# A change to a kernel

A Trainium2 kernel in raw Bass. Each change is traced through the code before it is run; then its result is given, and at the end why.

## The inputs

From the reference program:

~~~python
kernel_name = 'mk_flamingo_gated_d2_seqx_r4_350b77'
~~~

The reference program's inputs, by name, type and shape:

~~~text
x: float32 [8, 112, 256]
ctx_1024: float32 [8, 375, 256]
g_xattn: float32 [2]
g_ffn: float32 [2]
L0_xattn_gamma_x: float32 [256]
L0_xattn_beta_x: float32 [256]
L0_xattn_gamma_l: float32 [256]
L0_xattn_beta_l: float32 [256]
L0_xattn_Wq: float32 [256, 512]
L0_xattn_Wkv: float32 [256, 1024]
L0_xattn_Wo: float32 [512, 256]
L0_ffn_gate_w: float32 [256, 8]
L0_ffn_bias: float32 [8]
L0_ffn_up_w: float32 [8, 256, 1024]
L0_ffn_up_b: float32 [8, 1024]
L0_ffn_down_w: float32 [8, 1024, 256]
L0_ffn_down_b: float32 [8, 256]
L0_ffn_sw_up: float32 [256, 1024]
L0_ffn_sb_up: float32 [1024]
L0_ffn_sw_down: float32 [1024, 256]
L0_ffn_sb_down: float32 [256]
L1_xattn_Wq: float32 [256, 256]
L1_xattn_bq: float32 [256]
L1_xattn_Wk: float32 [256, 256]
L1_xattn_bk: float32 [256]
L1_xattn_Wv: float32 [256, 256]
L1_xattn_bv: float32 [256]
L1_xattn_Wo: float32 [256, 256]
L1_xattn_bo: float32 [256]
L1_ffn_sim_matrix: float32 [256, 16]
L1_ffn_gates: float32 [16]
L1_ffn_q_proj: float32 [16, 256, 64]
L1_ffn_k_proj: float32 [16, 256, 64]
L1_ffn_v_proj: float32 [16, 256, 64]
L1_ffn_o_proj: float32 [16, 64, 256]
~~~

## The kernel

This version passes the check below. Parts that the changes do not touch are left out, as marked.

~~~python
from contextlib import ExitStack
import numpy as np
import concourse.bass as bass
from concourse import mybir
F32 = mybir.dt.float32
F32R = mybir.dt.float32r
ALU = mybir.AluOpType
ACT = mybir.ActivationFunctionType
AX = mybir.AxisListType.X
P = 128
B, TQ, D = 8, 112, 256
TK = 375
TOK = B * TQ
KC = D // P
CR = TK // 3
H0, DH0 = 8, 64
NK0 = TK + TQ
KP0 = 122
NKP0 = 4 * KP0
E0, FF = 8, 1024
FM = FF // P
SLOT = P
NTILE = (2 * TOK - E0) // SLOT + E0
H1, DH1 = 16, 16
E1, DH2 = 16, 64
EPS = 1e-5
def positive(v):
    return not isinstance(v, int) or v > 0
def hold(eng, waits_seen):
    eng.sem_inc(waits_seen, 1)
def build(nc, a, out, xs, ys):
    ctx = ExitStack()
    with ctx:
        def sb(name, shape, dt=F32):
            return ctx.enter_context(nc.sbuf_tensor(name, shape, dt))
        def sem(name):
            return ctx.enter_context(nc.semaphore(name))
        ps = ctx.enter_context(nc.psum_tensor("ps", [P, 8, 512], F32))
# ... lines 39 to 51 left out
        OT = sb("OT", [P, 4, TOK])
# ... lines 53 to 62 left out
        wbuf0 = sb("wbuf0", [P, 2 * FM * D])
# ... lines 64 to 73 left out
        before = sb("before", [TQ, TQ])
# ... lines 75 to 89 left out
        b1 = sb("b1", [P, 2, KC])
        bv = sb("bv", [P, D])
        bo = sb("bo", [P, D])
        simm = sb("simm", [P, KC, E1])
        simsq = sb("simsq", [P, KC, E1])
        gates = sb("gates", [P, E1])
        sgate = sb("sgate", [P, E1])
        rw = sb("rw", [TQ, B, E1])
        st6c = sb("st6c", [CR, 3, 6])
        mvc = sb("mvc", [CR, 3, 2])
        vepsc = sb("vepsc", [CR, 3])
        rstdc = sb("rstdc", [CR, 3])
        n2 = sb("n2", [TQ, B + E1])
        rn2 = sb("rn2", [TQ, B + E1])
        gs = sb("gs", [TQ, 6, B])
        am = sb("am", [TQ, 4])
        ARENA = 27648
        arena = sb("arena", [P, ARENA])
        def layout(start, *shapes):
            views, at = [], start
            for shape in shapes:
                n = int(np.prod(shape[1:]))
                names = " ".join("abcd"[:len(shape) - 1])
                v = arena[0:shape[0], at:at + n].rearrange(
                    f"p ({names}) -> p {names}", **dict(zip("abcd", shape[1:])))
                views.append(v)
                at += n
            assert at <= ARENA, at
            return views
        (wq, wkv, wo, cx_0, cx_1, hat_0, hat_1, kvin_0, kvin_1, kaug_0, kaug_1, v_0, v_1, qa_0, qa_1, probs, pT,
         ) = layout(0, [P, KC, H0, P], [P, KC, 1024], [P, 4, D], [CR, 3, D], [CR, 3, D],
                    [CR, 3, D], [CR, 3, D], [P, KC, NKP0], [P, KC, NKP0], [P, H0, NKP0], [P, H0, NKP0],
                    [KP0, 4, 512], [KP0, 4, 512], [P, H0, TQ], [P, H0, TQ], [TQ, 4, NKP0], [KP0, 4, 4 * TQ])
        cx, hat, kvin, kaug = (cx_0, cx_1), (hat_0, hat_1), (kvin_0, kvin_1), (kaug_0, kaug_1)
        v0, qaug = (v_0, v_1), (qa_0, qa_1)
        (cy_0, cy_1, ctxT_0, ctxT_1, kT_0, kT_1, vm_0, vm_1, qt, qm_0, qm_1, probs1, pT1,
         ) = layout(0, [CR, 3, D], [CR, 3, D], [P, KC, TK], [P, KC, TK], [P, KC, TK], [P, KC, TK],
                    [CR, 3, H1, 32], [CR, 3, H1, 32], [P, KC, TQ], [P, H1, TQ], [P, H1, TQ],
                    [TQ, 4, TK], [CR, 2, 3 * TQ])
        cy, ctxT, kT = (cy_0, cy_1), (ctxT_0, ctxT_1), (kT_0, kT_1)
        vm, qm = (vm_0, vm_1), (qm_0, qm_1)
        (wqkv, wo1) = layout(ARENA - 6144 - 2048, [P, KC, E1, 3 * DH2], [P, E1 * DH2 // P, D])
        (mixT, xsq, xb_0, xb_1, qkv, mix0, mix1, qkT, scm, pr2, pT2, att, mixed, g1,
         ) = layout(0, [P, 8, TOK], [P, KC, TOK], [P, KC, TQ], [P, KC, TQ], [TQ, 2, 192], [TQ, 192], [TQ, 192],
                    [DH2, 2, TQ], [TQ, TQ], [TQ, TQ], [TQ, TQ], [TQ, DH2], [TQ, E1, DH2], [TQ, 16, B * E1])
        xb = (xb_0, xb_1)
        (wd, wu_0, wu_1, wu_2, wdc_0, wdc_1) = layout(
            0, [P, E0, FM * D], [P, KC, FF], [P, KC, FF], [P, KC, FF], [P, FM, D], [P, FM, D])
        wu, wdc = (wu_0, wu_1, wu_2), (wdc_0, wdc_1)
        sw_u = wbuf0[:, 0:FM * D].rearrange("p (c n) -> p c n", c=KC)
        sw_d = wbuf0[:, FM * D:2 * FM * D].rearrange("p (m n) -> p m n", m=FM)
        got = wbuf0[0:TQ, :].rearrange("p (k n) -> p k n", k=2 * B)
        flat = OT[:, :, :].rearrange("p c q -> p (c q)")
        hs = flat[:, 0:16 * TQ].rearrange("p (k n) -> p k n", k=4)
        he = flat[:, 0:2048].rearrange("p (k m n) -> p k m n", k=2, m=FM)
        xg = flat[:, 2048:2816].rearrange("p (k n) -> p k n", k=3)
        xgT = flat[:, 2816:3328].rearrange("p (k c n) -> p k c n", k=2, c=KC)
        s_const, s_x, s_w0, s_small, s_w1, s_wF = (sem(n) for n in (
            "consts_loaded", "x_loaded", "w_l0_loaded", "small_loaded", "w_l1_loaded", "w_l1ffn_loaded"))
        s_cx = [sem("ctx_loaded_even"), sem("ctx_loaded_odd")]
        s_fill = sem("constants_made")
        s_seen = sem("waits_seen")
        s_tanh = sem("gates_tanh")
        s_stat, s_rstd, s_xn = sem("stats_done"), sem("rstd_done"), sem("xn_done")
        s_xt, s_xte = sem("xn_transposed"), sem("xnT_ready")
        s_op = sem("outproj_done")
# ... lines 156 to 158 left out
        def ring(tag):
            return {n: sem(f"{tag}_{n}") for n in (
                "t1", "q", "k", "v", "t1e", "qe", "ke", "ve", "s", "max", "exp", "rinv",
                "norm", "pt", "pte", "pv", "ote")}
# ... lines 163 to 192 left out
        def _(sp):
            def ctx_load(n, dst, p):
                sp.dma_start(dst[p], a["ctx"][n, :, :].rearrange("(p t) d -> p t d", t=3)).then_inc(s_cx[p], 16)
            sp.dma_start(x[:, :, :], a["x"].rearrange("b q d -> q b d")).then_inc(s_x, 16)
            ctx_load(0, cx, 0)
# ... lines 198 to 220 left out
            ]
            for dst, src in small:
                sp.dma_start(dst, src).then_inc(s_small, 16)
            assert len(small) == N_SMALL
            sp.dma_start(sw_u, a["sw_up"].rearrange("(c p) n -> p c n", p=P)).then_inc(s_shw, 16)
# ... lines 226 to 228 left out
            with sp.Fori(0, 3) as i:
                for p in (0, 1):
                    sp.wait_ge(s_hat, i * 2 + p + 1)
                    ctx_load(i * 2 + p + 2, cx, p)
            sp.wait_ge(s_fill, N_FILL)
            for k in range(3):
                sp.dma_start(xs[k * B * TQ:(k + 1) * B * TQ, :].rearrange("(t p) d -> p t d", p=TQ), acc[:, :, :])\
# ... lines 236 to 240 left out
            def e_up_load(i):
                if i >= 3:
                    sp.wait_ge(s_eup, 2 * (i - 3) + 2)
                e = sp.value_load(owni[0:1, i:i + 1], min_val=0, max_val=E0 - 1)
                sp.dma_start(wu[i % 3], a["up_w"][bass.ds(e, 1), :, :].rearrange("a (c p) n -> p (a c) n", p=P))\
                  .then_inc(s_wu[i % 3], 16)
            def e_rows_load(i):
                if i >= 3:
                    sp.wait_ge(s_xgt, i - 2)
                sp.dma_start(xg[:, i % 3, :], xs[i * SLOT:(i + 1) * SLOT, :]).then_inc(s_xg[i % 3], 16)
            sp.wait_ge(s_own, 1)
            e_up_load(0)
            e_up_load(1)
            sp.wait_ge(s_scat, 16 * 2 * B)
            e_rows_load(0)
            e_rows_load(1)
            for i in range(NTILE):
                if i + 2 < NTILE:
                    e_up_load(i + 2)
                    e_rows_load(i + 2)
                if i:
                    sp.wait_ge(s_ye, i)
                    sp.dma_start(ys[(i - 1) * SLOT:i * SLOT, :], yo[:, (i - 1) % 2, :]).then_inc(s_yst[(i - 1) % 2], 16)
            sp.wait_ge(s_ye, NTILE)
            sp.dma_start(ys[(NTILE - 1) * SLOT:, :], yo[:, (NTILE - 1) % 2, :]).then_inc(s_yst[(NTILE - 1) % 2], 16)
            sp.wait_ge(s_edown, NTILE)
            ctx_load(0, cy, 0)
            ctx_load(1, cy, 1)
            sp.dma_start(wqkv, a["wqkv"].rearrange("(c p) e n -> p c e n", p=P)).then_inc(s_wF, 16)
            sp.dma_start(wo1, a["o_proj"].rearrange("(k p) n -> p k n", p=P)).then_inc(s_wF, 16)
            with sp.Fori(0, 3) as i:
                for p in (0, 1):
                    sp.wait_ge(L1["t1"], (i * 2 + p + 1) * KC)
                    ctx_load(i * 2 + p + 2, cy, p)
            for t in range(B):
                sp.wait_ge(s_y, t + 1)
                sp.dma_start(out[t, :, :], x[:, t, :]).then_inc(s_out, 16)
            sp.wait_ge(s_out, 16 * B)
        @block.gpsimd
        def _(pool):
            pool.memset(ones[:, :], 1.0).then_inc(s_fill, 1)
            pool.memset(mhalf[:, :], -0.5).then_inc(s_fill, 1)
            pool.memset(phalf[:, :], 0.5).then_inc(s_fill, 1)
            pool.memset(kvin_0[:, :, NK0:NKP0], 0.0).then_inc(s_fill, 1)
            pool.memset(kvin_1[:, :, NK0:NKP0], 0.0).then_inc(s_fill, 1)
            pool.memset(probs[:, :, NK0:NKP0], 0.0).then_inc(s_fill, 1)
            pool.memset(wtok[:, :, E0:E0 + 1], 1.0).then_inc(s_fill, 1)
            pool.memset(acc[:, :, :], 0.0).then_inc(s_fill, 1)
            pool.wait_ge(s_fill, N_FILL)
            chain = [0]
            def link(ins):
                chain[0] += 1
                ins.then_inc(s_link_p, 1)
                pool.wait_ge(s_link_p, chain[0])
            def tile_rstd(k):
                pool.wait_ge(s_stat, k + 1)
                link(pool.tensor_scalar(veps[:, :], mv[:, :, 1], EPS, None, ALU.add))
                pool.tensor_tensor(rstd[:, :], veps[:, :], mhalf[0:TQ, 0:B], ALU.pow).then_inc(s_rstd, 1)
            def ctx_norm(n, p, late=False):
# ... lines 300 to 302 left out
                pool.wait_ge(s_crstd, 2 * n + 1)
                pool.tensor_tensor(rstdc[:, :], vepsc[:, :], mhalf[0:CR, 0:3], ALU.pow).then_inc(s_crstd, 1)
                pool.wait_ge(s_crstd, 2 * n + 2)
                if positive(n - 1):
# ... lines 307 to 312 left out
            def latents(n, p):
                if positive(n - 1):
                    pool.wait_ge(L0["v"], (n - 1) * 4)
                pool.tensor_copy(kvin[p][:, :, TK:NK0], xnT[:, :, bass.ds(n * TQ, TQ)]).then_inc(s_lat, 1)
            ctx_norm(0, 0)
            tile_rstd(0)
# ... lines 319 to 327 left out
            tile_rstd(2)
            pool.wait_ge(s_zero, 16 * 3)
            pool.wait_ge(s_idx, 1)
            for k in range(2):
                for b in range(B):
                    pool.indirect_dma_start(
                        out=xs, out_offset=bass.IndirectOffsetOnAxis(ap=sloti[:, k * B + b:k * B + b + 1], axis=0),
                        in_=xn[:, b, :], in_offset=None).then_inc(s_scat, 16)
            pool.wait_ge(s_own, 1)
            for i in range(NTILE):
                if i >= 3:
                    pool.wait_ge(s_egelu, (i - 2) * FM)
                e8 = pool.value_load(owni[0:1, NTILE + i:NTILE + i + 1], min_val=0, max_val=(E0 - 1) * FM)
                pool.tensor_copy(bt[:, i % 3, :], upb[:, bass.ds(e8 + FM, FM)]).then_inc(s_bt, 1)
            pool.wait_ge(s_yst[0], 16 * ((NTILE + 1) // 2))
            pool.wait_ge(s_yst[1], 16 * (NTILE // 2))
            pool.wait_ge(s_down, 2 * FM)
            for b in range(B):
                for k in range(2):
                    pool.indirect_dma_start(
                        out=got[:, 2 * b + k, :], out_offset=None, in_=ys,
                        in_offset=bass.IndirectOffsetOnAxis(ap=sloti[:, k * B + b:k * B + b + 1], axis=0))\
                        .then_inc(s_got[b], 16)
            tile_rstd(3)
            pool.memset(vm_0[:, :, :, :], 0.0).then_inc(s_fill, 1)
            pool.memset(vm_1[:, :, :, :], 0.0).then_inc(s_fill, 1)
            tile_rstd(4)
            pool.wait_ge(s_gsum, 1)
            pool.tensor_tensor(rn2[:, :], n2[:, :], phalf[0:TQ, 0:B + E1], ALU.pow).then_inc(s_gpow, 1)
            def f_rows(n, p):
                if positive(n - 1):
                    pool.wait_ge(s_m, (n - 1) * 8)
                pool.tensor_copy(xb[p], xnT[:, :, bass.ds(n * TQ, TQ)]).then_inc(s_xb, 1)
            f_rows(0, 0)
            f_rows(1, 1)
            with pool.Fori(0, 3) as i:
                f_rows(i * 2 + 2, 0)
                f_rows(i * 2 + 3, 1)
        @block.scalar
        def _(act):
            def xnT_out(k, scale, bias):
                for t in range(B):
                    act.wait_ge(s_xt, k * B + t + 1)
                    for c in range(KC):
                        src = ps[:, t, c * TQ:(c + 1) * TQ]
                        dst = xnT[:, c, t * TQ:(t + 1) * TQ]
                        if scale is None:
                            ins = act.activation(dst, src, ACT.Copy)
                        else:
                            ins = act.activation(dst, src, ACT.Identity, scale=affine[:, scale, c:c + 1],
                                                 bias=affine[:, bias, c:c + 1])
                    ins.then_inc(s_xte, 1)
            act.wait_ge(s_const, 16 * N_CONST)
            def l0_t1(n, p):
                for c in range(KC):
                    act.wait_ge(L0["t1"], n * KC + c + 1)
                    if c == 0 and positive(n - 1):
                        act.wait_ge(L0["v"], (n - 1) * 4)
                    act.activation(kvin[p][:, c, 0:TK], ps[:, 5 + c, 0:TK], ACT.Identity,
                                   scale=affine[:, 0, c:c + 1], bias=affine[:, 1, c:c + 1]).then_inc(L0["t1e"], 1)
            def l0_q(n, p):
                for k in range(2):
                    act.wait_ge(L0["q"], n * 2 + k + 1)
                    if k == 0 and positive(n - 1):
                        act.wait_ge(L0["s"], (n - 1) * H0)
                    bank = (7, 5)[k]
                    act.activation(qaug[p][:, 4 * k:4 * k + 4, :].rearrange("p h q -> p (h q)"),
                                   ps[:, bank, 0:4 * TQ], ACT.Copy, scale=qsign[:, 0:1]).then_inc(L0["qe"], 1)
            def l0_v(n, p, j):
                act.wait_ge(L0["v"], n * 4 + j + 1)
                if j == 0 and positive(n - 1):
                    act.wait_ge(L0["pv"], (n - 1) * H0 // 2)
                act.activation(v0[p][:, j, :], ps[0:KP0, L0_BANK["v", j], :], ACT.Copy).then_inc(L0["ve"], 1)
            def l0_exp(n, h):
                g = n * H0 + h
                act.wait_ge(L0["max"], g + 1)
                if positive(g - 3):
                    act.wait_ge(L0["pt"], g - 3)
                act.activation(probs[:, h % 4, 0:NK0], ps[0:TQ, h % 2, 0:NK0], ACT.Exp, bias=negmax[0:TQ, h % 2:h % 2 + 1],
                               accum_out=rsum[0:TQ, h % 4:h % 4 + 1]).then_inc(L0["exp"], 1)
            def l0_pt(g):
                act.wait_ge(L0["pt"], g + 1)
                if g > 3:
                    act.wait_ge(L0["pv"], (g - 4) // 2 + 1)
                act.activation(pT[:, g % 4, :], ps[0:KP0, 2 + g % 2, 0:4 * TQ], ACT.Copy).then_inc(L0["pte"], 1)
            def l0_ot(n):
                act.wait_ge(L0["pv"], (n + 1) * H0 // 2)
                act.activation(OT[:, :, bass.ds(n * TQ, TQ)], ps[:, 4, 0:4 * TQ].rearrange("p (c q) -> p c q", c=4),
                               ACT.Copy).then_inc(L0["ote"], 1)
# ... lines 417 to 444 left out
            def sh_gelu(u):
                half, m = u // FM, u % FM
                act.wait_ge(s_up, u + 1)
                if u >= 4:
                    act.wait_ge(s_down, u - 3)
                act.activation(hs[:, u % 4, :], ps[:, u % 2, 0:4 * TQ], ACT.Gelu, bias=upb[:, m:m + 1]).then_inc(s_gelu, 1)
            act.wait_ge(s_rz, 1)
            act.activation(rt[:, 1, :], rt[:, 0, :], ACT.Exp, scale=-1.0).then_inc(s_rexp, 1)
# ... lines 453 to 462 left out
            for i in range(NTILE):
# ... lines 464 to 466 left out
                for m in range(FM):
                    if m % 4 == 0:
                        act.wait_ge(s_eup, 2 * i + m // 4 + 1)
                    act.activation(he[:, i % 2, m, :], ps[:, 2 * (i % 2) + m // 4, (m % 4) * SLOT:(m % 4 + 1) * SLOT],
                                   ACT.Gelu, bias=bt[:, i % 3, m:m + 1]).then_inc(s_egelu, 1)
            xnT_out(2, None, None)
            def l1_t1(n, p):
                for c in range(KC):
                    act.wait_ge(L1["t1"], n * KC + c + 1)
                    if c == 0 and positive(n - 1):
                        act.wait_ge(L1["v"], (n - 1) * 3)
                    act.activation(ctxT[p][:, c, :], ps[:, 5 + c, 0:TK], ACT.Copy).then_inc(L1["t1e"], 1)
            def l1_k(n, p):
                for c in range(KC):
                    act.wait_ge(L1["k"], n * KC + c + 1)
                    if c == 0 and positive(n - 1):
                        act.wait_ge(L1["s"], (n - 1) * H1)
                    act.activation(kT[p][:, c, :], ps[:, (6, 7)[c], 0:TK], ACT.Identity,
                                   bias=b1[:, 1, c:c + 1]).then_inc(L1["ke"], 1)
            def l1_exp(n, h):
                g = n * H1 + h
                act.wait_ge(L1["max"], g + 1)
                if positive(g - 3):
                    act.wait_ge(L1["pt"], g - 3)
                act.activation(probs1[:, h % 4, :], ps[0:TQ, h % 2, 0:TK], ACT.Exp, bias=negmax[0:TQ, h % 2:h % 2 + 1],
                               accum_out=rsum[0:TQ, h % 4:h % 4 + 1]).then_inc(L1["exp"], 1)
            def l1_pt(g, h):
                act.wait_ge(L1["pt"], g + 1)
                if positive(g - 1):
                    act.wait_ge(L1["pv"], g - 1)
                act.activation(pT1[:, h % 2, :], ps[0:CR, 2 + h % 2, 0:3 * TQ], ACT.Copy).then_inc(L1["pte"], 1)
            def l1_ot(n):
                act.wait_ge(L1["pv"], (n + 1) * H1)
                act.activation(OT[:, 0:KC, bass.ds(n * TQ, TQ)], ps[:, 4, 0:KC * TQ].rearrange("p (c q) -> p c q", c=KC),
                               ACT.Copy).then_inc(L1["ote"], 1)
            def l1_batch(n, p, nxt):
                for h in range(H1):
                    l1_exp(n, h)
                    if nxt and h == 2:
                        l1_t1(n + 1, 1 - p)
                    if nxt and h == 6:
                        l1_k(n + 1, 1 - p)
                    if h >= 2 or positive(n):
                        l1_pt(n * H1 + h - 2, (h - 2) % 16)
                    if h == 2 and positive(n):
                        l1_ot(n - 1)
# ... lines 513 to 528 left out
            def f_att(n, p, step):
# ... lines 530 to 533 left out
                if step == 2:
                    act.wait_ge(s_nm, n + 1)
                    act.activation(pr2, scm, ACT.Exp, bias=am[:, 0:1], accum_out=am[:, 1:2]).then_inc(s_ex, 1)
                if step == 4:
                    act.wait_ge(s_p2, n + 1)
# ... lines 539 to 548 left out
        def _(dve):
            chain = [0]
            def link(ins):
                chain[0] += 1
                ins.then_inc(s_link_v, 1)
                dve.wait_ge(s_link_v, chain[0])
            def ctx_stats(n, p):
                dve.wait_ge(s_cx[p], (n // 2 + 1) * 16 if isinstance(n, int) else n * 8 + (8 if p else 16))
                if positive(n):
                    dve.wait_ge(s_hat, n)
                for t in range(3):
                    ins = dve.bn_stats(st6c[:, t, :], cx[p][:, t, :])
                    ins.then_inc(s_cst, 1)
                dve.wait_ge(s_cst, n * 3 + 3)
                hold(dve, s_seen)
                for t in range(3):
                    ins = dve.bn_aggr(mvc[:, t, :], st6c[:, t, :])
                ins.then_inc(s_cstat, 1)
            def tile_stats(src):
                for t in range(B):
                    ins = dve.bn_stats(st6[:, t, :], src[:, t, :])
                link(ins)
                for t in range(B):
                    ins = dve.bn_aggr(mv[:, t, :], st6[:, t, :])
                ins.then_inc(s_stat, 1)
            def tile_norm(k, src, last=True):
                dve.wait_ge(s_rstd, k + 1)
                dve.wait_ge(s_stat, k + 1)
                for t in range(B):
                    ins = dve.tensor_scalar(xn[:, t, :], src[:, t, :], mv[:, t, 0:1], rstd[:, t:t + 1],
                                            ALU.subtract, ALU.mult)
                    if last:
                        ins.then_inc(s_xn, 1)
                if not last:
                    link(ins)
            def residual(k, g, bias):
                dve.wait_ge(s_tanh, 1)
                for t in range(B):
                    dve.wait_ge(s_op, k * B + t + 1)
                    src = ps[0:TQ, t, 0:D]
                    if bias is not None:
                        link(dve.tensor_tensor(xn[:, t, :], src, bias[0:TQ, :], ALU.add))
                        src = xn[:, t, :]
                    ins = dve.scalar_tensor_tensor(x[:, t, :], src, tgate[0:TQ, g:g + 1], x[:, t, :], ALU.mult, ALU.add)
                link(ins)
            dve.wait_ge(s_fill, N_FILL)
            ctx_stats(0, 0)
            dve.wait_ge(s_x, 16)
# ... lines 597 to 602 left out
            def l0_k(n, p, m):
                dve.wait_ge(L0["k"], n * 4 + m + 1)
                if m == 0 and positive(n - 1):
                    dve.wait_ge(L0["s"], (n - 1) * H0)
                bank = L0_BANK["k", m]
                for half in (0, 1):
                    src = ps[64 * half:64 * half + 64, bank, 0:NK0]
                    h = 2 * m + half
                    dve.tensor_tensor(kaug[p][0:64, h, 0:NK0], src, cos_t[64 * half:64 * half + 64, :], ALU.mult)
                    ins = dve.tensor_tensor(kaug[p][64:128, h, 0:NK0], src, sin_t[64 * half:64 * half + 64, :], ALU.mult)
                ins.then_inc(L0["ke"], 1)
            def softmax_max(L, g, h, n):
                dve.wait_ge(L["s"], g + 1)
                dve.tensor_reduce(negmax[0:TQ, h % 2:h % 2 + 1], ps[0:TQ, h % 2, 0:n], AX, ALU.max, negate=True)\
                   .then_inc(L["max"], 1)
            def softmax_norm(L, g, h, buf, n):
                dve.wait_ge(L["exp"], g + 1)
                r = h % 4
                dve.reciprocal(rinv[0:TQ, r:r + 1], rsum[0:TQ, r:r + 1]).then_inc(L["rinv"], 1)
                dve.wait_ge(L["rinv"], g + 1)
                dve.tensor_scalar(buf[:, r, 0:n], buf[:, r, 0:n], rinv[0:TQ, r:r + 1], None, ALU.mult)\
                   .then_inc(L["norm"], 1)
            def l0_batch(n, p, nxt, stats):
                for h in range(H0):
                    softmax_max(L0, n * H0 + h, h, NK0)
                    if nxt and h >= 4:
                        l0_k(n + 1, 1 - p, h - 4)
                    if h >= 1 or positive(n):
                        softmax_norm(L0, n * H0 + h - 1, (h - 1) % 8, probs, NKP0)
                    if stats and h == 2:
                        ctx_stats(n + 2, p)
# ... lines 634 to 641 left out
            def bc(v, n):
                return v.unsqueeze(2).broadcast_to([v.shape[0], v.shape[1], n])
            def bcm(v, m):
                return v.unsqueeze(1).broadcast_to([v.shape[0], m, v.shape[1]])
            def rv(k):
                return rt[:, k, :].rearrange("p (t e) -> p t e", t=B)
# ... lines 648 to 653 left out
            def first_largest(view, m, oh, work, iota_v, top, val, idx):
                link(dve.tensor_reduce(top, view, AX, ALU.max))
                link(dve.tensor_tensor(work, view, bc(top, m), ALU.is_lt))
                link(dve.tensor_scalar(work, work, 1000.0, None, ALU.mult))
                link(dve.tensor_tensor(work, work, iota_v, ALU.add))
                link(dve.tensor_reduce(idx, work, AX, ALU.min))
                link(dve.tensor_tensor(oh, work, bc(idx, m), ALU.is_equal))
# ... lines 661 to 695 left out
            def sh_take(half):
                dve.wait_ge(s_down, (half + 1) * FM)
                for k in range(2):
                    t = 4 * half + 2 * k
                    dve.tensor_copy(acc[:, t:t + 2, :].rearrange("p t d -> p (t d)"), ps[0:TQ, 2 + 2 * half + k, :])\
                       .then_inc(s_acc, 1)
            def e_rows(i):
                dve.wait_ge(s_xgt, i + 1)
                if i >= 2:
                    dve.wait_ge(s_eup, 2 * (i - 2) + 2)
                dve.tensor_copy(xgT[:, i % 2, :, :].rearrange("p c n -> p (c n)"), ps[:, 6 + i % 2, 0:KC * SLOT])\
                   .then_inc(s_xgte, 1)
            def e_down_w(i):
                if i >= 2:
                    dve.wait_ge(s_edown, i - 1)
                e = dve.value_load(owni[0:1, i:i + 1], min_val=0, max_val=E0 - 1)
                dve.tensor_copy(wdc[i % 2].rearrange("p m n -> p (m n)"),
                                wd[:, bass.ds(e, 1), :].rearrange("p a n -> p (a n)")).then_inc(s_wdc, 1)
            def e_take(i):
                dve.wait_ge(s_edown, i + 1)
                if i >= 2:
                    dve.wait_ge(s_yst[i % 2], 16 * (i // 2))
                dve.tensor_copy(yo[:, i % 2, :], ps[:, 4 + i % 2, 0:D]).then_inc(s_ye, 1)
# ... lines 719 to 738 left out
            link(dve.tensor_reduce(rs1[:, 0, :], acc[:, :, :], AX, ALU.max, apply_absolute_value=True))
            link(dve.tensor_scalar(rs1[:, 1, :], rs1[:, 0, :], 1e-6, None, ALU.add))
            link(dve.reciprocal(rs1[:, 2, :], rs1[:, 1, :]))
            link(dve.tensor_tensor(acc[:, :, :], acc[:, :, :], bc(rs1[:, 2, :], D), ALU.mult))
            link(dve.scalar_tensor_tensor(x[:, :, :], acc[:, :, :], tgate[0:TQ, 2:3], x[:, :, :], ALU.mult, ALU.add))
            tile_stats(x)
            tile_norm(3, x)
            def l1_q(n, p):
                for c in range(KC):
                    dve.wait_ge(L1["q"], n * KC + c + 1)
                    if positive(n):
                        dve.wait_ge(L1["qe"], n * KC)
                    dve.tensor_scalar(qt[:, c, :], ps[:, (7, 5)[c], 0:TQ], b1[:, 0, c:c + 1], 0.25,
                                      ALU.add, ALU.mult).then_inc(s_qt, 1)
                for c in range(KC):
                    dve.wait_ge(s_qt, n * KC + c + 1)
                    if c == 0 and positive(n - 1):
                        dve.wait_ge(L1["s"], (n - 1) * H1)
                    dve.tensor_tensor(qm[p][:, 8 * c:8 * c + 8, :], bcm(qt[:, c, :], 8), bc(headmask[:, :], TQ),
                                      ALU.mult).then_inc(L1["qe"], 1)
            def l1_v(n, p, j):
                dve.wait_ge(L1["v"], n * 3 + j + 1)
                if j == 0 and positive(n - 1):
                    dve.wait_ge(L1["pv"], (n - 1) * H1)
                src = ps[0:CR, (5, 6, 7)[j], 0:D].rearrange("p (g o d) -> p g o d", o=2, d=DH1)
                bias = bv[0:CR, :].rearrange("p (g o d) -> p g o d", o=2, d=DH1)
                dst = vm[p][:, j].rearrange("p (g o) d -> p g o d", o=2)
                for o in (0, 1):
                    ins = dve.tensor_tensor(dst[:, :, o, 16 * o:16 * o + 16], src[:, :, o, :], bias[:, :, o, :], ALU.add)
                ins.then_inc(L1["ve"], 1)
            def l1_batch(n, p, nxt):
                for h in range(H1):
                    softmax_max(L1, n * H1 + h, h, TK)
                    if nxt and h == 4:
                        l1_q(n + 1, 1 - p)
                    if nxt and h in (8, 10, 12):
                        l1_v(n + 1, 1 - p, (h - 8) // 2)
                    if h >= 1 or positive(n):
                        softmax_norm(L1, n * H1 + h - 1, (h - 1) % 16, probs1, TK)
            dve.wait_ge(s_fill, N_FILL + 2)
            l1_q(0, 0)
            for j in range(3):
                l1_v(0, 0, j)
            l1_batch(0, 0, True)
            with dve.Fori(0, 3) as i:
                l1_batch(i * 2 + 1, 1, True)
                l1_batch(i * 2 + 2, 0, True)
            l1_batch(7, 1, False)
            softmax_norm(L1, 8 * H1 - 1, 15, probs1, TK)
            residual(1, 1, bo)
            tile_stats(x)
            tile_norm(4, x)
            dve.wait_ge(s_gmm, 1)
            link(dve.tensor_copy(n2[:, 0:B], ps[0:TQ, 1, 0:B]))
            dve.tensor_copy(n2[:, B:], ps[0:TQ, 2, 0:E1]).then_inc(s_gsum, 1)
            dve.wait_ge(s_sge, 1)
            link(dve.tensor_scalar(sgate[:, :], sgate[:, :], 1.0, None, ALU.add))
# ... lines 796 to 799 left out
            def gv(k):
                return g1[:, k, :].rearrange("p (b e) -> p b e", b=B)
            link(dve.tensor_tensor(gv(0), ps[0:TQ, 0, 0:B * E1].rearrange("p (b e) -> p b e", b=B),
                                   bc(rn2[:, 0:B], E1), ALU.mult))
            link(dve.tensor_tensor(gv(0), gv(0), bcm(rn2[:, B:], B), ALU.mult))
            link(dve.tensor_tensor(gv(0), gv(0), bcm(gates[0:TQ, :], B), ALU.subtract))
            io16 = bcm(iota[0:TQ, :], B)
            first_largest(gv(0), E1, gv(4), gv(5), io16, gs[:, 0, :], None, gs[:, 1, :])
            link(dve.scalar_tensor_tensor(g1[:, 6, :], g1[:, 4, :], -8.0, g1[:, 0, :], ALU.mult, ALU.add))
            first_largest(gv(6), E1, gv(7), gv(8), io16, gs[:, 2, :], None, gs[:, 3, :])
            link(dve.tensor_tensor(g1[:, 9, :], g1[:, 4, :], g1[:, 7, :], ALU.add))
            link(dve.tensor_scalar(gs[:, 4, :], gs[:, 0, :], 0.0, None, ALU.is_le))
            link(dve.tensor_tensor(gv(9), gv(9), bc(gs[:, 4, :], E1), ALU.mult))
            link(dve.tensor_scalar(g1[:, 10, :], g1[:, 0, :], 0.0, None, ALU.is_gt))
            link(dve.tensor_tensor(g1[:, 9, :], g1[:, 9, :], g1[:, 10, :], ALU.add))
            link(dve.tensor_scalar(g1[:, 11, :], g1[:, 0, :], 0.0, None, ALU.max))
            link(dve.tensor_scalar(gs[:, 5, :], gs[:, 0, :], 0.0, None, ALU.max))
            dve.tensor_tensor(gv(1), gv(11), bc(gs[:, 5, :], E1), ALU.subtract).then_inc(s_gz, 1)
            dve.wait_ge(s_gexp, 1)
            link(dve.tensor_tensor(g1[:, 3, :], g1[:, 2, :], g1[:, 9, :], ALU.mult))
# ... lines 820 to 822 left out
            def rwe(n, e):
                return rw[:, bass.ds(n, 1), e:e + 1].rearrange("p a b -> p (a b)")
# ... lines 825 to 841 left out
            def f_att(n, p, step):
# ... lines 843 to 851 left out
                if step == 5:
                    dve.wait_ge(s_o, n + 1)
                    dve.wait_ge(s_ri, n + 1)
                    dve.tensor_scalar(att, ps[0:TQ, 7, 0:DH2], am[:, 2:3], None, ALU.mult).then_inc(s_att, 1)
                    dve.wait_ge(s_att, n + 1)
                    dve.tensor_tensor(mixed, bcm(att, E1),
# ... lines 858 to 877 left out
        def _(pe):
            def T(dst, src, k):
                return pe.transpose(dst, src, ident[0:k, 0:k])
            def xn_T(k, j):
                for t in range(B):
                    pe.wait_ge(s_xn, j * B + t + 1)
                    for c in range(KC):
                        ins = T(ps[:, t, c * TQ:(c + 1) * TQ], xn[:, t, c * P:(c + 1) * P], TQ)
                    ins.then_inc(s_xt, 1)
            pe.wait_ge(s_const, 16 * N_CONST)
            def l0_t1(n, p):
                pe.wait_ge(s_hat, n + 1)
                for c in range(KC):
                    l0_bank_free(n, "t1", c)
                    for t in range(3):
                        ins = T(ps[:, 5 + c, t * CR:(t + 1) * CR], hat[p][:, t, c * P:(c + 1) * P], CR)
                    ins.then_inc(L0["t1"], 1)
            def l0_bank_free(n, kind, j):
                evac, count, back = L0_PREV[kind, j]
                if positive(n - back + 1):
                    pe.wait_ge(L0[evac], (n - back) * L0_PER[evac] + count)
            def l0_q(n, p):
                pe.wait_ge(s_lat, n + 1)
                for k in range(2):
                    bank = L0_BANK["q", k]
                    l0_bank_free(n, "q", k)
                    for h in range(4):
                        for c in range(KC):
                            ins = pe.matmul(ps[:, bank, h * TQ:(h + 1) * TQ], wq[:, c, 4 * k + h, :],
                                            kvin[p][:, c, TK:NK0], start=(c == 0), stop=(c == KC - 1))
                    ins.then_inc(L0["q"], 1)
# ... lines 909 to 921 left out
            def l0_s(n, p, h):
                g = n * H0 + h
                if h == 0:
                    pe.wait_ge(L0["qe"], (n + 1) * 2)
                    pe.wait_ge(L0["ke"], (n + 1) * 4)
                if positive(g - 1):
                    pe.wait_ge(L0["exp"], g - 1)
                pe.matmul(ps[0:TQ, h % 2, 0:NK0], qaug[p][:, h, :], kaug[p][:, h, 0:NK0], start=True, stop=True)\
                  .then_inc(L0["s"], 1)
            def l0_pt(g, h):
                pe.wait_ge(L0["norm"], g + 1)
                if positive(g - 1):
                    pe.wait_ge(L0["pte"], g - 1)
                for j in range(4):
                    ins = T(ps[0:KP0, 2 + h % 2, j * TQ:(j + 1) * TQ], probs[:, h % 4, j * KP0:(j + 1) * KP0], TQ)
                ins.then_inc(L0["pt"], 1)
# ... lines 938 to 981 left out
            l0_pv(7, 6)
            def out_proj(wt, src, chunks, start_bank=0):
                for t in range(B):
                    for c in range(chunks):
                        ins = pe.matmul(ps[0:TQ, t, 0:D], src[:, c, t * TQ:(t + 1) * TQ], wt[:, c, :],
                                        start=(c == 0), stop=(c == chunks - 1))
                    ins.then_inc(s_op, 1)
# ... lines 989 to 1000 left out
            def sh_up(u):
                half, m = u // FM, u % FM
                if u >= 2:
                    pe.wait_ge(s_gelu, u - 1)
                for c in range(KC):
                    ins = pe.matmul(ps[:, u % 2, 0:4 * TQ], sw_u[:, c, m * P:(m + 1) * P],
                                    xnT[:, c, half * 4 * TQ:(half + 1) * 4 * TQ], start=(c == 0), stop=(c == KC - 1))
                ins.then_inc(s_up, 1)
# ... lines 1009 to 1022 left out
            def ranks():
                pe.wait_ge(s_mask, 1)
                pe.matmul(ps[0:TQ, 6, 0:B * E0], before[:, :], rt[:, 9, :], start=True, stop=False, skip_group_check=True)
                for b in range(B):
                    m = rt[:, 9, b * E0:(b + 1) * E0].unsqueeze(1).broadcast_to([TQ, B - b, E0])
                    ins = pe.matmul(ps[0:TQ, 6, (b + 1) * E0:(B + 1) * E0].rearrange("p (t e) -> p t e", e=E0),
                                    ones[0:TQ, 0:TQ], m, start=False, stop=(b == B - 1), skip_group_check=True)
                ins.then_inc(s_rank, 1)
            def w_T(half):
                pe.wait_ge(s_route, 1)
                if half:
                    pe.wait_ge(s_wte, 1)
                for t in range(4):
                    ins = T(ps[0:E0 + 1, 7, t * TQ:(t + 1) * TQ], wtok[:, 4 * half + t, :], TQ)
                ins.then_inc(s_wt, 1)
# ... lines 1038 to 1050 left out
            def e_rows(i):
                pe.wait_ge(s_xg[i % 3], 16 * (i // 3 + 1))
                if i >= 2:
                    pe.wait_ge(s_xgte, i - 1)
                for c in range(KC):
                    ins = T(ps[:, 6 + i % 2, c * SLOT:(c + 1) * SLOT], xg[:, i % 3, c * P:(c + 1) * P], SLOT)
                ins.then_inc(s_xgt, 1)
            def e_up(i):
                pe.wait_ge(s_wu[i % 3], 16 * (i // 3 + 1))
                pe.wait_ge(s_xgte, i + 1)
                for m in range(FM):
                    if m % 4 == 0 and i >= 2:
                        pe.wait_ge(s_egelu, (i - 2) * FM + m + 4)
                    for c in range(KC):
                        ins = pe.matmul(ps[:, 2 * (i % 2) + m // 4, (m % 4) * SLOT:(m % 4 + 1) * SLOT],
                                        wu[i % 3][:, c, m * P:(m + 1) * P], xgT[:, i % 2, c, :],
                                        start=(c == 0 and m % 4 == 0), stop=(c == KC - 1), skip_group_check=True)
                    if m % 4 == 3:
                        ins.then_inc(s_eup, 1)
            def e_down(i):
                pe.wait_ge(s_wdc, i + 1)
                if i >= 2:
                    pe.wait_ge(s_ye, i - 1)
                for m in range(FM):
                    pe.wait_ge(s_egelu, i * FM + m + 1)
                    ins = pe.matmul(ps[:, 4 + i % 2, 0:D], he[:, i % 2, m, :], wdc[i % 2][:, m, :], start=(m == 0),
                                    stop=(m == FM - 1))
                ins.then_inc(s_edown, 1)
# ... lines 1079 to 1095 left out
            def l1_t1(n, p):
                pe.wait_ge(s_cx[p], (n // 2 + 5) * 16 if isinstance(n, int) else n * 8 + (8 if p else 16) + 64)
                if positive(n):
                    pe.wait_ge(L1["ve"], n * 3)
                for c in range(KC):
                    for t in range(3):
                        ins = T(ps[:, 5 + c, t * CR:(t + 1) * CR], cy[p][:, t, c * P:(c + 1) * P], CR)
                    ins.then_inc(L1["t1"], 1)
            def l1_q(n, p):
                for k in range(KC):
                    bank = (7, 5)[k]
                    if k == 0:
                        if positive(n):
                            pe.wait_ge(L1["ve"], n * 3)
                    else:
                        pe.wait_ge(L1["t1e"], n * KC + 1)
                    for c in range(KC):
                        ins = pe.matmul(ps[:, bank, 0:TQ], w1[:, 0, c, k * P:(k + 1) * P],
                                        xnT[:, c, bass.ds(n * TQ, TQ)], start=(c == 0), stop=(c == KC - 1))
                    ins.then_inc(L1["q"], 1)
            def l1_k(n, p):
                pe.wait_ge(L1["t1e"], (n + 1) * KC)
                pe.wait_ge(s_qt, n * KC + 1)
                for k in range(KC):
                    for c in range(KC):
                        ins = pe.matmul(ps[:, (6, 7)[k], 0:TK], w1[:, 1, c, k * P:(k + 1) * P], ctxT[p][:, c, :],
                                        start=(c == 0), stop=(c == KC - 1))
                    ins.then_inc(L1["k"], 1)
            def l1_v(n, p, j):
                if j == 0:
                    pe.wait_ge(s_qt, (n + 1) * KC)
                else:
                    pe.wait_ge(L1["ke"], n * KC + j)
                for c in range(KC):
                    ins = pe.matmul(ps[0:CR, (5, 6, 7)[j], 0:D], ctxT[p][:, c, j * CR:(j + 1) * CR], w1[:, 2, c, :],
                                    start=(c == 0), stop=(c == KC - 1))
                ins.then_inc(L1["v"], 1)
            def l1_s(n, p, h):
                g = n * H1 + h
                if h == 0:
                    pe.wait_ge(L1["qe"], (n + 1) * KC)
                    pe.wait_ge(L1["ke"], (n + 1) * KC)
                if positive(g - 1):
                    pe.wait_ge(L1["exp"], g - 1)
                pe.matmul(ps[0:TQ, h % 2, 0:TK], qm[p][:, h, :], kT[p][:, h // 8, :], start=True, stop=True)\
                  .then_inc(L1["s"], 1)
            def l1_pt(g, h):
                pe.wait_ge(L1["norm"], g + 1)
                if positive(g - 1):
                    pe.wait_ge(L1["pte"], g - 1)
                for j in range(3):
                    ins = T(ps[0:CR, 2 + h % 2, j * TQ:(j + 1) * TQ], probs1[:, h % 4, j * CR:(j + 1) * CR], TQ)
                ins.then_inc(L1["pt"], 1)
            def l1_pv(g, h, n, p):
                pe.wait_ge(L1["pte"], g + 1)
                if h == 0:
                    pe.wait_ge(L1["ve"], (n + 1) * 3)
                    if positive(n):
                        pe.wait_ge(L1["ote"], n)
                pair = h // 2
                r, col = 32 * (pair % 4), (pair // 4) * TQ
                for j in range(3):
                    ins = pe.matmul(ps[r:r + 32, 4, col:col + TQ], vm[p][:, j, h, :], pT1[:, h % 2, j * TQ:(j + 1) * TQ],
                                    start=(j == 0 and h % 2 == 0), stop=(j == 2 and h % 2 == 1), tile_position=(0, r))
                ins.then_inc(L1["pv"], 1)
            def l1_batch(n, p, nxt):
                for h in range(H1):
                    l1_s(n, p, h)
                    if nxt:
                        if h == 2:
                            l1_t1(n + 1, 1 - p)
                        if h == 4:
                            l1_q(n + 1, 1 - p)
                        if h == 6:
                            l1_k(n + 1, 1 - p)
                        if h in (8, 10, 12):
                            l1_v(n + 1, 1 - p, (h - 8) // 2)
                    if h >= 2 or positive(n):
                        l1_pt(n * H1 + h - 2, (h - 2) % 16)
                    if h >= 3:
                        l1_pv(n * H1 + h - 3, h - 3, n, p)
                    elif positive(n):
                        l1_pv(n * H1 + h - 3, h + 13, n - 1, 1 - p)
            pe.wait_ge(s_w1, 64)
            l1_t1(0, 0)
            l1_q(0, 0)
            l1_k(0, 0)
            for j in range(3):
# ... lines 1184 to 1188 left out
            l1_batch(7, 1, False)
            l1_pv(8 * H1 - 3, 13, 7, 1)
            l1_pt(8 * H1 - 2, 14)
            l1_pv(8 * H1 - 2, 14, 7, 1)
            l1_pt(8 * H1 - 1, 15)
            l1_pv(8 * H1 - 1, 15, 7, 1)
            pe.wait_ge(L1["ote"], B)
            out_proj(w1[:, 3], OT, KC)
            xn_T(3, 3)
            pe.wait_ge(s_xte, 4 * B)
            pe.wait_ge(s_gsq, 2)
            for b in range(B):
                for c in range(KC):
                    pe.matmul(ps[0:TQ, 0, b * E1:(b + 1) * E1], xnT[:, c, b * TQ:(b + 1) * TQ], simm[:, c, :],
                              start=(c == 0), stop=(c == KC - 1))
                for c in range(KC):
                    pe.matmul(ps[0:TQ, 1, b:b + 1], xsq[:, c, b * TQ:(b + 1) * TQ], ones[:, 0:1],
                              start=(c == 0), stop=(c == KC - 1))
            for c in range(KC):
                ins = pe.matmul(ps[0:TQ, 2, 0:E1], ones[:, 0:TQ], simsq[:, c, :], start=(c == 0), stop=(c == KC - 1))
            ins.then_inc(s_gmm, 1)
            pe.wait_ge(s_wF, 32)
            def f_qkv(n, p, g):
                if g == 0:
                    pe.wait_ge(s_xb, n + 1)
                    if isinstance(n, int) and n == 0:
                        pe.wait_ge(s_gz, 1)
                if positive(n * 8 + g - 3):
                    pe.wait_ge(s_mx, n * 8 + g - 3)
                for c in range(KC):
                    ins = pe.matmul(ps[0:TQ, g % 4, 0:384], xb[p][:, c, :],
                                    wqkv[:, c, 2 * g:2 * g + 2, :].rearrange("p e n -> p (e n)"),
                                    start=(c == 0), stop=(c == KC - 1))
                ins.then_inc(s_m, 1)
            def f_att(n, p, step):
                if step == 1:
# ... lines 1225 to 1228 left out
                    T(ps[0:DH2, 4, 0:TQ], qkv[:, p, 0:64], TQ)
                    T(ps[0:DH2, 4, TQ:2 * TQ], qkv[:, p, 64:128], TQ).then_inc(s_qk, 1)
                if step == 2:
                    pe.wait_ge(s_qkTe, n + 1)
# ... lines 1233 to 1236 left out
                if step == 5:
                    pe.wait_ge(s_p2e, n + 1)
                    pe.matmul(ps[0:TQ, 7, 0:DH2], pT2, qkv[:, p, 128:192], start=True, stop=True).then_inc(s_o, 1)
                if step == 7:
                    pe.wait_ge(s_mixd, n + 1)
# ... lines 1242 to 1268 left out
def constants():
# ... lines 1270 to 1279 left out
    c["iota"] = np.tile(np.arange(16, dtype=np.float32), (P, 1))
    c["before"] = np.triu(np.ones((TQ, TQ), np.float32), 1)
    c["lower"] = np.tile((SLOT * np.tril(np.ones((E0, E0), np.float32), -1)).reshape(1, -1), (TQ, 1))
    c["edges"] = np.tile(SLOT * np.arange(7, dtype=np.float32), (TQ, 1))
# ... lines 1284 to 1286 left out
def kernel(**inputs):
# ... lines 1288 to 1290 left out
    def chunks(v):
        return v.reshape(KC, P).T
# ... lines 1293 to 1311 left out
    aps = {k: nc.dram_tensor("in_" + k, v.shape, mybir.dt.from_np(v.dtype), kind="ExternalInput").ap()
           for k, v in arrays.items()}
    out = nc.dram_tensor("out", (B, TQ, D), F32, kind="ExternalOutput").ap()
    xs = nc.dram_tensor("slot_rows", (NTILE * SLOT, D), F32).ap()
    ys = nc.dram_tensor("slot_out", (NTILE * SLOT, D), F32).ap()
# ... lines 1317 to 1320 left out
~~~

## The check

Each version is built for the chip and then run in the instruction-level simulator with its race detector on. The run must end, and the outputs must be finite and agree with the reference within bounds. A version can fail by a data race, a semaphore race, a deadlock, NaN or inf, wrong values, a read of memory that it has not written, or a refusal by the build. The simulator fills memory that was never written with NaN and refuses most reads of bytes that still belong to an earlier tile.

## Change 1, to the kernel above

~~~diff
--- before.py
+++ after.py
@@ -122,13 +122,18 @@
                     [KP0, 4, 512], [KP0, 4, 512], [P, H0, TQ], [P, H0, TQ], [TQ, 4, NKP0], [KP0, 4, 4 * TQ])
         cx, hat, kvin, kaug = (cx_0, cx_1), (hat_0, hat_1), (kvin_0, kvin_1), (kaug_0, kaug_1)
         v0, qaug = (v_0, v_1), (qa_0, qa_1)
-        (cy_0, cy_1, ctxT_0, ctxT_1, kT_0, kT_1, vm_0, vm_1, qt, qm_0, qm_1, probs1, pT1,
-         ) = layout(0, [CR, 3, D], [CR, 3, D], [P, KC, TK], [P, KC, TK], [P, KC, TK], [P, KC, TK],
-                    [CR, 3, H1, 32], [CR, 3, H1, 32], [P, KC, TQ], [P, H1, TQ], [P, H1, TQ],
+        VROW = H1 * P
+        (ctxT_0, ctxT_1, kT_0, kT_1, vm_0, vm_1, qt, qm_0, qm_1, probs1, pT1,
+         ) = layout(0, [P, KC, TK], [P, KC, TK], [P, KC, TK], [P, KC, TK],
+                    [CR, 3 * VROW + P], [CR, 3 * VROW + P], [P, KC, TQ], [P, H1, TQ], [P, H1, TQ],
                     [TQ, 4, TK], [CR, 2, 3 * TQ])
+        spare = OT[0:CR, 2:4, :].rearrange("p c q -> p (c q)")
+        cy_0 = spare[:, 0:3 * D].rearrange("p (t d) -> p t d", t=3)
+        cy_1 = spare[:, 3 * D:6 * D].rearrange("p (t d) -> p t d", t=3)
         cy, ctxT, kT = (cy_0, cy_1), (ctxT_0, ctxT_1), (kT_0, kT_1)
         vm, qm = (vm_0, vm_1), (qm_0, qm_1)
-        (wqkv, wo1) = layout(ARENA - 6144 - 2048, [P, KC, E1, 3 * DH2], [P, E1 * DH2 // P, D])
+        (wqkv,) = layout(ARENA - 6144, [P, KC, E1, 3 * DH2])
+        wo1 = wbuf0[:, 0:2048].rearrange("p (k n) -> p k n", k=E1 * DH2 // P)
         (mixT, xsq, xb_0, xb_1, qkv, mix0, mix1, qkT, scm, pr2, pT2, att, mixed, g1,
          ) = layout(0, [P, 8, TOK], [P, KC, TOK], [P, KC, TQ], [P, KC, TQ], [TQ, 2, 192], [TQ, 192], [TQ, 192],
                     [DH2, 2, TQ], [TQ, TQ], [TQ, TQ], [TQ, TQ], [TQ, DH2], [TQ, E1, DH2], [TQ, 16, B * E1])
@@ -267,6 +272,7 @@
             ctx_load(0, cy, 0)
             ctx_load(1, cy, 1)
             sp.dma_start(wqkv, a["wqkv"].rearrange("(c p) e n -> p c e n", p=P)).then_inc(s_wF, 16)
+            sp.wait_ge(s_stat, 4)
             sp.dma_start(wo1, a["o_proj"].rearrange("(k p) n -> p k n", p=P)).then_inc(s_wF, 16)
             with sp.Fori(0, 3) as i:
                 for p in (0, 1):
@@ -349,8 +355,8 @@
                         in_offset=bass.IndirectOffsetOnAxis(ap=sloti[:, k * B + b:k * B + b + 1], axis=0))\
                         .then_inc(s_got[b], 16)
             tile_rstd(3)
-            pool.memset(vm_0[:, :, :, :], 0.0).then_inc(s_fill, 1)
-            pool.memset(vm_1[:, :, :, :], 0.0).then_inc(s_fill, 1)
+            pool.memset(vm_0, 0.0).then_inc(s_fill, 1)
+            pool.memset(vm_1, 0.0).then_inc(s_fill, 1)
             tile_rstd(4)
             pool.wait_ge(s_gsum, 1)
             pool.tensor_tensor(rn2[:, :], n2[:, :], phalf[0:TQ, 0:B + E1], ALU.pow).then_inc(s_gpow, 1)
@@ -760,11 +766,12 @@
                 dve.wait_ge(L1["v"], n * 3 + j + 1)
                 if j == 0 and positive(n - 1):
                     dve.wait_ge(L1["pv"], (n - 1) * H1)
-                src = ps[0:CR, (5, 6, 7)[j], 0:D].rearrange("p (g o d) -> p g o d", o=2, d=DH1)
-                bias = bv[0:CR, :].rearrange("p (g o d) -> p g o d", o=2, d=DH1)
-                dst = vm[p][:, j].rearrange("p (g o) d -> p g o d", o=2)
-                for o in (0, 1):
-                    ins = dve.tensor_tensor(dst[:, :, o, 16 * o:16 * o + 16], src[:, :, o, :], bias[:, :, o, :], ALU.add)
+                for c in range(KC):
+                    src = ps[0:CR, (5, 6, 7)[j], c * P:(c + 1) * P].rearrange("p (h d) -> p h d", d=DH1)
+                    bias = bv[0:CR, c * P:(c + 1) * P].rearrange("p (h d) -> p h d", d=DH1)
+                    at = j * VROW + c * 8 * P
+                    dst = vm[p][:, at:at + 8 * (P + DH1)].rearrange("p (h x) -> p h x", x=P + DH1)[:, :, 0:DH1]
+                    ins = dve.tensor_tensor(dst, src, bias, ALU.add)
                 ins.then_inc(L1["ve"], 1)
             def l1_batch(n, p, nxt):
                 for h in range(H1):
@@ -1152,11 +1159,11 @@
                     pe.wait_ge(L1["ve"], (n + 1) * 3)
                     if positive(n):
                         pe.wait_ge(L1["ote"], n)
-                pair = h // 2
-                r, col = 32 * (pair % 4), (pair // 4) * TQ
+                c = h // 8
                 for j in range(3):
-                    ins = pe.matmul(ps[r:r + 32, 4, col:col + TQ], vm[p][:, j, h, :], pT1[:, h % 2, j * TQ:(j + 1) * TQ],
-                                    start=(j == 0 and h % 2 == 0), stop=(j == 2 and h % 2 == 1), tile_position=(0, r))
+                    at = j * VROW + h * P
+                    ins = pe.matmul(ps[:, 4, c * TQ:(c + 1) * TQ], vm[p][:, at:at + P], pT1[:, h % 2, j * TQ:(j + 1) * TQ],
+                                    start=(j == 0 and h % 8 == 0), stop=(j == 2 and h % 8 == 7))
                 ins.then_inc(L1["pv"], 1)
             def l1_batch(n, p, nxt):
                 for h in range(H1):
~~~

### Trace

1. Hunks in order.
 - Layout: `cy_0`, `cy_1` leave the arena for `OT[0:CR, 2:4, :]`. `vm_0`, `vm_1` become `[CR, 3 * VROW + P]`. Every later view of that `layout` call moves. `wqkv` now starts at `ARENA - 6144`. `wo1` moves to `wbuf0[:, 0:2048]`.
 - SP: `sp.wait_ge(s_stat, 4)` is added between the `wqkv` and `wo1` loads.
 - Pool: the two memsets name the flat `vm` views; `s_fill` still rises by 2.
 - DVE `l1_v`: two adds per `j`, one per chunk `c`, written with a step of 144; `L1["ve"]` is unchanged.
 - PE `l1_pv`: full 128-column weights into bank 4, with start and stop per 8 heads instead of per pair; `L1["pv"]` is unchanged.

2. Arena offsets, in fp32 columns. `ctxT` and `kT` are 2 * 375 = 750 each, so four of them occupy 0–3000. `VROW` = 16 * 128 = 2048 and a `vm` is 3 * 2048 + 128 = 6272: `vm_0` is 3000–9272 and `vm_1` is 9272–15544. `qt` (224) ends at 15768. The two `qm` (1792 each) end at 19352. `probs1` (1500) ends at 20852. `pT1`, 2 * 336 = 672, ends at 21524. The assertion `at <= ARENA` holds, since 21524 is below 27648.
 `wqkv` has 2 * 16 * 192 = 6144 columns, starting at 27648 - 6144 = 21504. So `pT1` at 20852–21524 and `wqkv` at 21504–27648 share columns 21504–21523, 20 columns on partitions 0–124. Before the change the list ended at 1536 + 3000 + 3072 + 224 + 3584 + 1500 + 672 = 13588 and `wqkv` began at 19456, so they were apart.

3. Which accesses meet there? `pT1` slot 1 is 21188–21524; its last third (`j` = 2) holds queries 0–111 at 21412–21524, so queries 92–111 lie in `wqkv`. In `wqkv` these are `c` = 0, `e` = 0, columns 0–19.
 The writer of `pT1` is `act.activation(pT1[:, h % 2, :], ...)`, which uses slot 1 for every odd head, first at head 1 of batch 0. It waits on `L1["pt"]`, and for `g` > 1 on `L1["pv"]`. The reader is `l1_pv` at `j` = 2.
 The other writer is `sp.dma_start(wqkv, ...).then_inc(s_wF, 16)`, issued after `sp.wait_ge(s_edown, NTILE)`.

4. Is that DMA ordered before the ACT write? Its completion shows in `s_wF`, and the one printed wait on it is `pe.wait_ge(s_wF, 32)`, after `s_gmm`, hence after all of layer 1's attention. The ACT chain back from `L1["pt"]` goes through `L1["norm"]`, `exp`, `s`, and to `l1_t1(0, 0)`, which waits on `s_cx[0]`, the semaphore of another DMA. The Trainium skill's DMA page states that DMAs on one engine or queue are not ordered with each other, and that the completion semaphore is the ordering available. So `s_cx` says nothing of `wqkv`.
 Could the new `s_stat` wait supply the order? SP waits there for DVE; it neither waits for `wqkv` nor signals ACT. Issue of the DMA precedes, but its writes remain unordered with ACT's writes of `pT1` slot 1 and PE's reads of it. Followed to a failure: two unordered writes to the same SBUF bytes.

5. The values behind it: if the DMA lands early, ACT overwrites 20 columns of expert 0's query weights on 125 rows with transposed probabilities, and `f_qkv` reads those rows at `g` = 0. If it lands late, it replaces probabilities before `l1_pv` reads them. Either way the numbers are wrong as well, but the values remain finite.

6. Does `cy` inside `OT` collide? Flat `OT` has 3584 columns; `cy` occupies 1792–3328. `he` ends at 2048, `xg` at 2816, `xgT` at 3328. All are read by PE up to the last `e_down`, and the loads follow `sp.wait_ge(s_edown, NTILE)`. The Trainium skill's tensor engine page says matmuls complete in program order, so the final `s_edown` covers the earlier PE reads. `l1_ot` writes `OT[:, 0:KC, ...]`, columns 0–1791, so it stays clear; `out_proj(w1[:, 3], OT, KC)` reads chunks 0 and 1 only.

7. Does `wo1` overwrite something live? `wbuf0` holds `got`, gathered after `s_down` and consumed by DVE in lines partly left out. DVE then links `acc` and `x` and runs `tile_stats(x)` for norm 3. `tile_rstd(3)` waits `s_stat` 4, so 4 is that pass, behind the linked residual. No deadlock follows: the `ys` stores feeding `s_yst` were issued before this wait, and contexts 0 and 1 are already issued.

8. `vm` indices. DVE writes head `h` = 8c + k at `j * 2048 + c * 1024 + k * 144`, which is `h * 128 + 16 * k` within the row, 16 wide. The largest slice end, at `j` = 2, `c` = 1, is 4096 + 1024 + 1152 = 6272, exactly the view. PE reads `j * 2048 + h * 128` for 128 columns, so the head lands on output partitions 16 * (h % 8), matching the former `32 * (pair % 4)` plus 16 for an odd head. The other columns are zero from the memsets, and `dve.wait_ge(s_fill, N_FILL + 2)` precedes `l1_v`.
 The memsets come after `tile_rstd(3)`'s `s_stat` wait, so the former `wd` bytes under `vm` are no longer in use.

9. Bank 4: `start` falls at `j` = 0 for h = 0 and h = 8. The second clears the bank's written bits, by the Trainium skill's PSUM page, but not the data; chunk 0's group stopped at h = 7 and is not added to afterwards. Head 0 of the next batch waits `L1["ote"]`. This closes.

10. Operands: `l1_v` has one PSUM input and one SBUF input; the matmul is K = 125, M = 128, N = 112 into one bank. All are legal.

11. Weighing: the 20-column overlap of `pT1` and `wqkv` is certain by arithmetic, and no printed wait orders the two writers. Wrong weights would also show at the end, but the race is met first, in layer 1. Forecast: a data race between the `wqkv` load and ACT's `pT1` write or PE's read.

Verdict before the run: it fails with a data race (chance of passing: 4 in 100).

### Result

The version failed with a data race.

~~~text
RaceCondition: Single-core race (core 0)
WRITE(arena) without proper synchronization with prior op WRITE(arena) that updates w_l1ffn_loaded to 16, but this WRITE only waited on w_l1ffn_loaded >= 0. The prior op is SDMA packets on HWDGE queue of SP (qSPDynamicHW) engines 0,1,2,3,4,5,6,7,8,9,10,11,12,13,14,15 (#117 on engine 0).
Prior Instruction I-525 :  SP DMACopy out=[dt.float32@arena_set+21504:[[27648, 128], [3072, 2], [1, 3072]]] in=[dt.float32@in_wqkv_set:[[3072, 128], [393216, 2], [1, 3072]]] queue=qSPDynamicHW mode=Copy oob_is_err=True cce_op=AluOpType.bypass single_packet=False ant_dge_precooked=True  update:S[w_l1ffn_loaded]+=16
Current Instruction I-2140 : ACT Activation wait:S[l1_pt]>=2 out=[dt.float32@arena_set+21188:[[27648, 125], [1, 336]]] in=[dt.float32@ps_set+1536:[[4096, 125], [1, 336]], 0, 1, 0] func=ActivationFunctionType.Copy  update:S[l1_pte]++1
~~~

## Trying a fix

Steps 2 to 4 already found this fault. I-2140 is ACT's head-1 `pT1` write, columns 21188–21524; I-525 loads `wqkv` from 21504. `w_l1ffn_loaded >= 0` means that ACT had no wait on that load. A repair must separate the 20 shared columns; moving the 224-column `qt` out suffices.

~~~diff
--- before.py
+++ after.py
@@ -124,7 +124,7 @@
         v0, qaug = (v_0, v_1), (qa_0, qa_1)
         VROW = H1 * P
-        (ctxT_0, ctxT_1, kT_0, kT_1, vm_0, vm_1, qt, qm_0, qm_1, probs1, pT1,
+        (ctxT_0, ctxT_1, kT_0, kT_1, vm_0, vm_1, qm_0, qm_1, probs1, pT1,
          ) = layout(0, [P, KC, TK], [P, KC, TK], [P, KC, TK], [P, KC, TK],
-                    [CR, 3 * VROW + P], [CR, 3 * VROW + P], [P, KC, TQ], [P, H1, TQ], [P, H1, TQ],
+                    [CR, 3 * VROW + P], [CR, 3 * VROW + P], [P, H1, TQ], [P, H1, TQ],
                     [TQ, 4, TK], [CR, 2, 3 * TQ])
         spare = OT[0:CR, 2:4, :].rearrange("p c q -> p (c q)")
@@ -150,4 +150,5 @@
         xg = flat[:, 2048:2816].rearrange("p (k n) -> p k n", k=3)
         xgT = flat[:, 2816:3328].rearrange("p (k c n) -> p k c n", k=2, c=KC)
+        qt = flat[:, 3328:3328 + KC * TQ].rearrange("p (c q) -> p c q", c=KC)
         s_const, s_x, s_w0, s_small, s_w1, s_wF = (sem(n) for n in (
             "consts_loaded", "x_loaded", "w_l0_loaded", "small_loaded", "w_l1_loaded", "w_l1ffn_loaded"))
~~~

The layer 1 list now ends at 21300, below `wqkv` at 21504. `qt` takes 3328–3552 of `OT`, past `cy` and `xgT`, and `l1_ot` writes only 0–1791. Layer 0's reads of that part ended before DVE passed `s_op`. The remaining risk is a later fault that the race hid, such as the `wo1` load over `got`, whose consumers are partly left out. That weighs little against passing. Chance of passing: 86 in 100.

The patched version passed the check.

The run confirms that the patch removes the race, and the whole patched version passes; it was not run on a chip. The patch cures the fault: the bytes are now apart, no wait is added, and the changes to `cy`, `wo1`, `vm` and bank 4 stay. The words "must separate the 20 shared columns" are too strong: issuing the `wqkv` load only after PE's last read of `pT1` would also be correct. A wait in ACT for the load would not be, since ACT's copy would then overwrite the loaded weights. The forecast's claim about `s_op` is likely but rests on the left-out call of `residual` for layer 0. The move of `qt` was tested only together with the rest.

## Why change 1 failed

The deciding rule is from the Trainium skill's DMA page: the full completion count of a load is what shows that its data has landed, and completion of a load issued before it on the same queue does not. Before the change these lines needed no such wait, because 5868 columns lay between the end of `pT1` and `wqkv`. The test `at <= ARENA` compares one list with the arena, not with another list.

A chip would be harmed too: a load that lands before ACT's last odd-head copy leaves probabilities in the weights that `f_qkv` reads (not run).

The trace in hindsight. The forecast was right. Step 2 decided it with its two column numbers, and steps 3 and 4 found the pair of writes that was then reported.

Step 5 is false in "If it lands late, it replaces probabilities before `l1_pv` reads them": a load landing after a head's read replaces spent values, and one landing after the last odd head's read leaves all numbers right. "Either way the numbers are wrong as well" is false for the same reason. Its "query weights" is a guess, since the order inside the 192 columns is set in left-out lines.

Step 7 rests on left-out lines for DVE's use of `got`. The patched version keeps the `cy`, `wo1`, `vm` and bank 4 changes that steps 6 to 9 closed, and it passes.

To carry over. When a change enlarges buffers in an arena that several `layout` calls share, add up the new end and compare it with the start of every view from another `layout` call that is written, or still holds needed data, while these buffers are in use, not only with the arena's size.
